# Work in the expert tile loop moved between the vector and scalar engines: rounding, result scaling and the per-expert weight copy

A Trainium2 kernel in raw Bass, reviewed for correctness before it was run.

## The reference

~~~python
import numpy as np
import jax
import jax.numpy as jnp
def _softmax(x, axis=-1):
    return jax.nn.softmax(x, axis=axis)
def _gelu(x):
    return jax.nn.gelu(x, approximate=True)
def _silu(x):
    return jax.nn.silu(x)
def _sigmoid(x):
    return jax.nn.sigmoid(x)
def _layernorm(x, axis=-1, eps=1e-05):
    m = jnp.mean(x, axis=axis, keepdims=True)
    v = jnp.var(x, axis=axis, keepdims=True)
    return (x - m) / jnp.sqrt(v + eps)
def _scatter_add(tgt, idx, src, axis=0):
    return tgt.at[idx].add(src)
def _segment_sum(src, seg, n):
    return jax.ops.segment_sum(src, seg, n)
kernel_name = 'mk_macaron_d1_jaxref_r8_d97eaf'
def setup_inputs(seed: int=0):
    np.random.seed(seed)
    _w = jnp.asarray
    def _L0_attn_setup():
        import jax, jax.numpy as jnp
        import numpy as np
        HIDDEN = 128
        TILE = 128
        key = jax.random.key(seed)
        ks = jax.random.split(key, 9)
        B, S, D = (2, 512, HIDDEN)
        s = 1.0 / np.sqrt(D)
        return {'batch': jax.random.normal(ks[0], (B, S, D), jnp.float32), 'Wq': jax.random.normal(ks[1], (D, D), jnp.float32) * s, 'bq': jax.random.normal(ks[2], (D,), jnp.float32) * 0.01, 'Wk': jax.random.normal(ks[3], (D, D), jnp.float32) * s, 'bk': jax.random.normal(ks[4], (D,), jnp.float32) * 0.01, 'Wv': jax.random.normal(ks[5], (D, D), jnp.float32) * s, 'bv': jax.random.normal(ks[6], (D,), jnp.float32) * 0.01, 'Wo': jax.random.normal(ks[7], (D, D), jnp.float32) * s, 'bo': jax.random.normal(ks[8], (D,), jnp.float32) * 0.01}
    _L0_attn_in = _L0_attn_setup()
    def _L0_ffn_setup():
        import jax, jax.numpy as jnp
        import numpy as np
        TOP_K = 2
        E = 8
        D = 128
        F = 256
        B, S = (2, 128)
        key = jax.random.key(seed)
        ks = jax.random.split(key, 8)
        sc = 0.02
        return {'x_bsD': jax.random.normal(ks[0], (B, S, D), dtype=jnp.float32), 'router_DE': jax.random.normal(ks[1], (D, E), dtype=jnp.float32) * sc, 'w_in_shared_FD': jax.random.normal(ks[2], (F, D), dtype=jnp.float32) * sc, 'w_out_shared_DF': jax.random.normal(ks[3], (D, F), dtype=jnp.float32) * sc, 'w_swiglu_FD': jax.random.normal(ks[4], (F, D), dtype=jnp.float32) * sc, 'w_in_eDF': jax.random.normal(ks[5], (E, D, F), dtype=jnp.float32) * sc, 'w_swiglu_eDF': jax.random.normal(ks[6], (E, D, F), dtype=jnp.float32) * sc, 'w_out_eFD': jax.random.normal(ks[7], (E, F, D), dtype=jnp.float32) * sc}
    _L0_ffn_in = _L0_ffn_setup()
    _d = {'L0_attn_batch': _L0_attn_in['batch'], 'L0_attn_Wq': _L0_attn_in['Wq'], 'L0_attn_bq': _L0_attn_in['bq'], 'L0_attn_Wk': _L0_attn_in['Wk'], 'L0_attn_bk': _L0_attn_in['bk'], 'L0_attn_Wv': _L0_attn_in['Wv'], 'L0_attn_bv': _L0_attn_in['bv'], 'L0_attn_Wo': _L0_attn_in['Wo'], 'L0_attn_bo': _L0_attn_in['bo'], 'L0_ffn_router_DE': _L0_ffn_in['router_DE'], 'L0_ffn_w_in_shared_FD': _L0_ffn_in['w_in_shared_FD'], 'L0_ffn_w_out_shared_DF': _L0_ffn_in['w_out_shared_DF'], 'L0_ffn_w_swiglu_FD': _L0_ffn_in['w_swiglu_FD'], 'L0_ffn_w_in_eDF': _L0_ffn_in['w_in_eDF'], 'L0_ffn_w_swiglu_eDF': _L0_ffn_in['w_swiglu_eDF'], 'L0_ffn_w_out_eFD': _L0_ffn_in['w_out_eFD']}
    _x0 = _d['L0_attn_batch']
    _d['L0_attn_batch'] = jax.random.normal(jax.random.fold_in(jax.random.key(seed), 1), (16, 512, 128), dtype=_x0.dtype)
    del _x0
    return _d
def reference(L0_attn_batch, L0_attn_Wq, L0_attn_bq, L0_attn_Wk, L0_attn_bk, L0_attn_Wv, L0_attn_bv, L0_attn_Wo, L0_attn_bo, L0_ffn_router_DE, L0_ffn_w_in_shared_FD, L0_ffn_w_out_shared_DF, L0_ffn_w_swiglu_FD, L0_ffn_w_in_eDF, L0_ffn_w_swiglu_eDF, L0_ffn_w_out_eFD):
    def _L0_attn_ref(batch, Wq, bq, Wk, bk, Wv, bv, Wo, bo):
        import jax, jax.numpy as jnp
        import numpy as np
        HIDDEN = 128
        TILE = 128
        B, S, D = batch.shape
        scale = 1.0 / np.sqrt(D)
        T = S // TILE
        q = batch @ Wq.T + bq
        k = batch @ Wk.T + bk
        v = batch @ Wv.T + bv
        k_t = k.reshape(B, T, TILE, D)
        v_t = v.reshape(B, T, TILE, D)
        scores = jnp.einsum('bqd,btkd->btqk', q, k_t) * scale
        w = jax.nn.softmax(scores, axis=-1)
        out = jnp.einsum('btqk,btkd->bqd', w, v_t)
        norm = w.sum(axis=-1).sum(axis=1)[..., None]
        out = out / (norm + 1e-06)
        return out @ Wo.T + bo
    def _L0_ffn_ref(x_bsD, router_DE, w_in_shared_FD, w_out_shared_DF, w_swiglu_FD, w_in_eDF, w_swiglu_eDF, w_out_eFD):
        import jax, jax.numpy as jnp
        import numpy as np
        TOP_K = 2
        E = 8
        D = 128
        F = 256
        B, S = (2, 128)
        b, s, d = x_bsD.shape
        x_aD = x_bsD.reshape(-1, d)
        a = x_aD.shape[0]
        scores_aE = x_aD @ router_DE
        topv_aK, topi_aK = jax.lax.top_k(scores_aE, TOP_K)
        masked_aE = jnp.full_like(scores_aE, -jnp.inf)
        masked_aE = masked_aE.at[jnp.arange(a)[:, None], topi_aK].set(topv_aK)
        gates_Ea = jax.nn.sigmoid(masked_aE.astype(jnp.float32)).astype(x_aD.dtype).T
        routed_in_EaD = x_aD[None, :, :] * gates_Ea[:, :, None]
        routed_in_EaD = jax.lax.stop_gradient(routed_in_EaD)
        mid_EaF = jnp.einsum('ead,edf->eaf', routed_in_EaD, w_in_eDF)
        sw_EaF = jnp.einsum('ead,edf->eaf', routed_in_EaD, w_swiglu_eDF)
        h_EaF = jax.nn.silu(mid_EaF) * sw_EaF
        out_EaD = jnp.einsum('eaf,efd->ead', h_EaF, w_out_eFD)
        shared_aF = jax.nn.silu(x_aD @ w_in_shared_FD.T) * (x_aD @ w_swiglu_FD.T)
        shared_out_aD = jax.lax.stop_gradient(shared_aF @ w_out_shared_DF.T)
        out_aD = shared_out_aD + jnp.sum(out_EaD, axis=0)
        return out_aD.reshape(b, s, d)
    x = L0_attn_batch
    x = x + 0.5 * _L0_ffn_ref(_layernorm(x, axis=-1), L0_ffn_router_DE, L0_ffn_w_in_shared_FD, L0_ffn_w_out_shared_DF, L0_ffn_w_swiglu_FD, L0_ffn_w_in_eDF, L0_ffn_w_swiglu_eDF, L0_ffn_w_out_eFD)
    x = x + _L0_attn_ref(_layernorm(x, axis=-1), L0_attn_Wq, L0_attn_bq, L0_attn_Wk, L0_attn_bk, L0_attn_Wv, L0_attn_bv, L0_attn_Wo, L0_attn_bo)
    x = x + 0.5 * _L0_ffn_ref(_layernorm(x, axis=-1), L0_ffn_router_DE, L0_ffn_w_in_shared_FD, L0_ffn_w_out_shared_DF, L0_ffn_w_swiglu_FD, L0_ffn_w_in_eDF, L0_ffn_w_swiglu_eDF, L0_ffn_w_out_eFD)
    return x
_drawn_inputs = setup_inputs
def setup_inputs(seed=0):
    import zlib
    import numpy as np
    out = dict(_drawn_inputs(seed))
    spreads = {}
    factors = {'L0_attn_bq': 8.0,
     'L0_attn_bk': 8.0,
     'L0_attn_bv': 5.242,
     'L0_attn_bo': 5.433,
     'L0_ffn_router_DE': 8.0,
     'L0_ffn_w_in_shared_FD': 6.836,
     'L0_ffn_w_out_shared_DF': 6.76,
     'L0_ffn_w_swiglu_FD': 6.826,
     'L0_ffn_w_in_eDF': 8.0,
     'L0_ffn_w_swiglu_eDF': 8.0,
     'L0_ffn_w_out_eFD': 8.0}
    for name, (base, spread) in spreads.items():
        noise = np.random.default_rng([zlib.crc32(name.encode()), seed]).standard_normal(out[name].shape)
        drawn = base * np.exp(spread * noise) if base else spread * noise
        out[name] = jnp.asarray(drawn.astype(out[name].dtype))
    for name, factor in factors.items():
        out[name] = (out[name] * factor).astype(out[name].dtype)
    return out
~~~

## The kernel before

This version passed the check below.

Parts that the change does not touch are left out, as marked.

~~~python
from contextlib import ExitStack
import concourse.bass as bass
from concourse import mybir
F32 = mybir.dt.float32
F32R = mybir.dt.float32r
BF16 = mybir.dt.bfloat16
I32 = mybir.dt.int32
U32 = mybir.dt.uint32
ACT = mybir.ActivationFunctionType
ALU = mybir.AluOpType
AXX = mybir.AxisListType.X
P = 128
BT = 4
TOPK = 2
EPS = 1e-5
ds = bass.ds
class Steps:
    def __init__(self, eng, sem, n=0):
        self.eng, self.sem, self.n = eng, sem, n
    def did(self, ins):
        ins.then_inc(self.sem, 1)
        self.n += 1
# ... lines 23 to 27 left out
def macaron(nc, batch, wq, bq, wk, bk, wv, bv, wo, bo, router, w_in_sh, w_out_sh, w_sw_sh,
            w_in_e, w_sw_e, w_out_e, out):
    B, S, D = batch.shape
    E, _, F = w_in_e.shape
    N = B * S
    T = N // P
    NB = T // BT
    W = BT * P
    G = S // P
    FC = F // P
    assert D == P and S == W and FC == 2 and E == 8
    CAP = N + 2 * P
    SLOTS = 8
    XB = 10
    NT = TOPK * T // 2 + E - 1
    NW = -(-NT // SLOTS)
    NTAB = NW * SLOTS
    DUMMY = 8
    assert NTAB - TOPK * T // 2 <= DUMMY
    AT_DEST, AT_GATE = D, D + 1
    ROW = D + 2
    PADS = TOPK * N
    SCALE = float(D) ** -0.5
    SENT = BT * TOPK * 16
    RB = 4
    AB = 3
    YBUFS = 4
    EARLY = 3
    WOVEN = 6
    LATE = EARLY + WOVEN
    GROUPS = [(0, 1), (1, 4), (4, 8), (8, 12), (12, 16)]
    LAST_OF = {hi - 1: g for g, (lo, hi) in enumerate(GROUPS)}
    FIRST_OF = {lo: g for g, (lo, hi) in enumerate(GROUPS)}
    x_t = batch.rearrange("b (j p) d -> p (b j) d", p=P)
    out_t = out.rearrange("b (j p) d -> p (b j) d", p=P)
    pairs = nc.dram_tensor("pairs", [E * CAP + DUMMY * 2 * P, ROW], F32).ap()
    results = nc.dram_tensor("results", [PADS + (E + DUMMY) * 2 * P, D], F32).ap()
    results_t = results[0:PADS, :].rearrange("(k t p) d -> p k t d", k=TOPK, p=P)
    with ExitStack() as ctx:
        def sb(name, shape, dt=F32, mem=ctx):
            return mem.enter_context(nc.sbuf_tensor(name, shape, dt))
        def sem(name):
            return ctx.enter_context(nc.semaphore(name))
        def sems(name, n):
            return [sem(f"{name}{i}") for i in range(n)]
        bank = [ctx.enter_context(nc.psum_tensor(f"bank{i}", [P, 512], F32)) for i in range(8)]
        X = sb("X", [P, T, D])
        XTR = sb("XTR", [P, N])
        WE = sb("WE", [P, E * 4 * F], F32R)
        WOE = sb("WOE", [P, E * FC * D])
        SHH = sb("SHH", [P, 2 * F], F32R)
        SHL = sb("SHL", [P, 2 * F], F32R)
        WOS = sb("WOS", [P, FC, D])
        WT = sb("WT", [P, 3, D])
        RT = sb("RT", [P, E])
# ... lines 83 to 109 left out
        SC = sb("SC", [P, BT, E])
        TOP = sb("TOP", [P, 2, BT, 8])
        TOPI = sb("TOPI", [P, BT, 8], U32)
        TNH = sb("TNH", [P, 2, BT, TOPK])
        HOT = sb("HOT", [P, BT, TOPK, E])
        HOTB = sb("HOTB", [P, BT + 2, E], BF16)
        CUMB = sb("CUMB", [P, BT, E], BF16)
        RANK = sb("RANK", [P, BT, E])
        PICK = sb("PICK", [P, BT, TOPK, E])
        POS = sb("POS", [P, RB, BT, TOPK], U32)
# ... lines 120 to 166 left out
        def pe_score(pe, n, xt):
            pe.wait_ge(k["xt_copied"], n + 1)
            if n:
                pe.wait_ge(k["topped"], n)
# ... lines 171 to 208 left out
        def pool_scatter(pool, n, buf, pay, sent):
# ... lines 210 to 212 left out
            for j in range(BT):
                for c in range(TOPK):
                    pool.indirect_dma_start(pairs, bass.IndirectOffsetOnAxis(ap=POS[:, buf, j, c:c + 1], axis=0),
                                            pay[:, c, j, :], None).then_inc(sent, 16)
        def dve_table_ends(dve, st, ffn):
            dve.wait_ge(k["rank_taken"], NB * (ffn + 1))
# ... lines 219 to 239 left out
        def dve_table_rows(dve, st):
# ... lines 241 to 257 left out
            st.settle()
            dve.tensor_copy(next_row[:, :], region[:, :]).then_inc(k["table_done"], 1)
        def dve_table(dve, st, ffn):
            dve_table_ends(dve, st, ffn)
            dve_table_experts(dve, st)
            dve_table_rows(dve, st)
        def sp_pad(sp, ffn):
# ... lines 265 to 268 left out
            for e in range(E):
                row = sp.snap(pads[e], min_val=e * CAP, max_val=e * CAP + N)
                sp.dma_start(pairs[ds(row, 2 * P), :].rearrange("(h p) r -> p h r", p=P), pad_rows[:, 2 * e:2 * e + 2, :]).then_inc(k["padded"], 16)
            sp.wait_ge(k["padded"], 16 * E * (ffn + 1))
        with ExitStack() as mem:
            PAY = sb("PAY1", [P, RB, TOPK, BT, ROW], mem=mem)
            XT1 = XTR[:, 0:RB * W].rearrange("p (r w) -> p r w", r=RB)
            XTH = sb("XTH1", [P, RB, W], F32R, mem=mem)
            XTL = sb("XTL1", [P, RB, W], F32R, mem=mem)
            SSG = sb("SSG1", [P, FC, W], mem=mem)
            HID = sb("HID1", [P, 3, FC * W], mem=mem)
# ... lines 280 to 282 left out
            SHT = sb("SHT", [P, 2 * F], mem=mem)
# ... lines 284 to 288 left out
            ST = sb("ST1", [P, T, 6], mem=mem)
            MV = sb("MV1", [P, T, 2], mem=mem)
            SD = sb("SD1", [P, T], mem=mem)
            RST = sb("RST1", [P, T], mem=mem)
# ... lines 293 to 317 left out
            def _(pool):
# ... lines 319 to 355 left out
                def scatter(n, c):
# ... lines 357 to 362 left out
                    pool.indirect_dma_start(
                        pairs, bass.IndirectOffsetOnAxis(ap=POS[:, b % RB, j, c:c + 1], axis=0),
                        PAY[:, b % RB, c, j, :], None).then_inc(scattered1[b % RB], 16)
                second(0)
                for n in range(NB * BT):
# ... lines 368 to 378 left out
            def _(act):
# ... lines 380 to 390 left out
                def copy(b):
                    act.wait_ge(k["xt_turned"], b + 1)
                    if b >= RB:
                        act.wait_ge(k["xt_split"], b - RB + 1)
                    act.activation(XT1[:, b % RB, :], bank[0][:, :], ACT.Copy).then_inc(k["xt_copied"], 1)
                def high(b):
                    if b >= RB:
                        act.wait_ge(k["up1"], b - RB + 1)
                    act.activation(XTH[:, b % RB, :], bank[0][:, :], ACT.Copy).then_inc(k["xt_high"], 1)
                def gate(b):
                    act.wait_ge(k["topped"], b + 1)
# ... lines 402 to 408 left out
                act.wait_ge(k["bias_loaded"], 8 * 16)
                act.activation(bq_s[:, :], bq_s[:, :], ACT.Copy, scale=SCALE).then_inc(act_s, 1)
                for i in range(-2, NB):
                    if 0 <= i + 1 < NB:
# ... lines 413 to 425 left out
                    if i == 6:
                        act.wait_ge(k["weights_loaded"], 48)
                        act.activation(WE[:, :].rearrange("p (e h f) -> p e h f", e=E, h=2)[:, :, 0, :],
                                       stage[:, :].rearrange("p (e f) -> p e f", e=E), ACT.Copy).then_inc(k["weights_high"], 1)
            @block.vector
            def _(dve):
# ... lines 432 to 457 left out
                def gate(b):
# ... lines 459 to 461 left out
                    dve.tensor_scalar(PAY[:, b % RB, :, :, AT_GATE:AT_GATE + 1],
                                      TNH[:, b % 2, :, :].rearrange("p j c -> p c j").unsqueeze(3),
                                      0.5, 0.5, ALU.mult, ALU.add).then_inc(k["gated"], 1)
                def low(b):
                    dve.wait_ge(k["xt_high"], b + 1)
# ... lines 467 to 495 left out
                def bias_weights():
                    dve.wait_ge(k["prep_done"], 3)
                    for n in range(3):
                        st.did(dve.tensor_copy(bias_part[:, n, :, :], bias_in[:, :, :]))
                        st.settle()
                        if n < 2:
                            st.did(dve.tensor_tensor(bias_in[:, :, :], bias_in[:, :, :], bias_part[:, n, :, :], ALU.subtract))
                            st.settle()
                    st.did(dve.tensor_scalar(bias_mask[:, 0, :, :], bias_part[:, 0, :, :], ident[0:3, 0:1], None, ALU.mult))
                    st.settle()
                    st.did(dve.scalar_tensor_tensor(out=bias_mask[:, 1, :, :], in0=bias_part[:, 1, :, :],
                                                    scalar=ident[0:3, 1:2], in1=bias_mask[:, 0, :, :],
                                                    op0=ALU.mult, op1=ALU.add))
                    st.settle()
                    st.did(dve.scalar_tensor_tensor(out=bias3[:, :, :], in0=bias_part[:, 2, :, :],
                                                    scalar=ident[0:3, 2:3], in1=bias_mask[:, 1, :, :],
                                                    op0=ALU.mult, op1=ALU.add))
                    st.settle()
                def weights_low(part):
                    dve.wait_ge(k["weights_high"], 1)
                    two = slice(part * E // 4, (part + 1) * E // 4)
                    we = WE[:, :].rearrange("p (e h f) -> p e h f", e=E, h=2)[:, two, :, :]
                    st.did(dve.tensor_tensor(we[:, :, 1, :], stage[:, :].rearrange("p (e f) -> p e f", e=E)[:, two, :],
                                             we[:, :, 0, :].bitcast(F32), ALU.subtract))
# ... lines 520 to 556 left out
            def _(pe):
                def up(b, c):
                    if b == 0:
                        if c == 0:
                            pe.wait_ge(k["prep_split"], 1)
                        else:
                            pe.wait_ge(k["prep_done"], 3)
                    pe.wait_ge(k["xt_split"], b + 1)
# ... lines 565 to 647 left out
        def act_kept_high(act, b, lo, KH):
            act.wait_ge(k["xt_copied"], NB + b + 1)
            if b >= lo + 2:
                act.wait_ge(k["up1"], NB - WOVEN + b - 1)
            act.activation(KH[:, b % 2, :], XTR[:, W * b:W * (b + 1)], ACT.Copy).then_inc(k["xt_high"], 1)
        def act_shared(act, lo, hi, KH, SSG):
            for i in range(lo - 2, hi - 1):
# ... lines 655 to 660 left out
        def dve_shared_step(dve, i, lo, hi, KH, KL, SSG, HID):
# ... lines 662 to 666 left out
            if lo <= i + 1 < hi:
                b = i + 1
                for c in range(FC):
                    dve.wait_ge(k[f"silu{c}"], NB - WOVEN + b + 1)
                    dve.tensor_tensor(HID[:, b % 2, c * W:(c + 1) * W], bank[3 + 2 * c][:, :], SSG[:, c, :], ALU.mult)\
                       .then_inc(k[f"hid{c}"], 1)
            if lo <= i < hi:
                dve.wait_ge(k["down"], NB - WOVEN + i + 1)
                dve.scalar_tensor_tensor(out=x_block(i), in0=bank[6][:, :].rearrange("p (j d) -> p j d", d=D),
                                         scalar=0.5, in1=x_block(i), op0=ALU.mult, op1=ALU.add)\
                   .then_inc(k["shared_added"], 1)
        def experts(ffn):
            done = NT * ffn
            with ExitStack() as own:
                mem = ctx if ffn else own
                XS = sb(f"XS{ffn}", [P, XB, 2, ROW], mem=mem)
                YO = sb(f"YO{ffn}", [P, XB, 2, D], mem=mem)
                XG = sb(f"XG{ffn}", [P, 2, 2, D], mem=mem)
                XSH = sb(f"XSH{ffn}", [P, 2, 2 * P], F32R, mem=mem)
                XSL = sb(f"XSL{ffn}", [P, 2, 2 * P], F32R, mem=mem)
                WX = sb(f"WX{ffn}", [P, 2, 2, 2 * F], F32R, mem=mem)
                SG = sb(f"SG{ffn}", [P, 2, FC * 2 * P], mem=mem)
                HT = sb(f"HT{ffn}", [P, 2, FC * 2 * P], mem=mem)
                halves = 2 * WOVEN if ffn else 0
                ALL = NT + halves
                past = NT * ffn
                gap = NT / (halves + 1)
                tile_at, half_at = [], []
                for i in range(NT):
                    if len(half_at) < halves and i >= gap * (len(half_at) + 1):
                        half_at.append(len(tile_at))
                        tile_at.append(None)
                    tile_at.append(i)
                def is_half(n):
                    return tile_at[n] is None
                def halves_to(n):
                    return half_at.index(n) + 1
                def half_of(n):
                    return EARLY + half_at.index(n) // 2, half_at.index(n) % 2
                def half_x(n):
                    b, h = half_of(n)
                    return XTR[:, W * b + 2 * P * h:W * b + 2 * P * (h + 1)]
                def slot(i):
                    return (done + i) % XB
                def turns(i):
                    return (done + i) // XB
                class Numbers:
                    def __init__(self, eng, name):
                        self.eng = eng
                        self.words = [eng.alloc_register(f"{name}_word{ffn}_{i}") for i in range(2)]
                        self.numbers = [eng.alloc_register(f"{name}_expert{ffn}_{i}") for i in range(4)]
                    def load_word(self, r):
                        self.eng.reg_load(self.words[r % 2], words_of[0:1, r:r + 1])
                    def unpack(self, i):
                        n = self.numbers[i % 4]
                        self.eng.reg_alu(n, self.words[i // SLOTS % 2], 3 * (i % SLOTS), ALU.logical_shift_right)
                        self.eng.reg_alu(n, n, E - 1, ALU.bitwise_and)
                    def ahead(self, i):
                        if i % SLOTS == 0:
                            self.load_word(i // SLOTS)
                        self.unpack(i)
                    def expert(self, i):
                        return self.eng.snap(self.numbers[i % 4], min_val=0, max_val=E - 1)
                @block.vector
                def _(dve):
                    dve.wait_ge(k["table_done"], ffn + 1)
                    no = Numbers(dve, "dve")
                    def weights(n):
                        i = tile_at[n]
                        e = no.expert(i)
                        dve.tensor_copy(WX[:, n % 2, :, :].rearrange("p h f -> p (h f)"),
                                        WE[:, ds(e * 4 * F, 4 * F)]).then_inc(k["e_weights"], 1)
                    def product(n):
                        dve.wait_ge(k["e_silu"], past + n + 1)
                        dve.wait_ge(k["e_up1"], past + n + 1)
                        dve.tensor_tensor(HT[:, n % 2, :], bank[4 + n % 2][:, :], SG[:, n % 2, :], ALU.mult)\
                           .then_inc(k["e_hid"], 1)
                    def low(n):
                        dve.wait_ge(k["xs_high"], past + n + 1)
                        x = half_x(n) if is_half(n) else bank[tile_at[n] % 2][:, 0:2 * P]
                        dve.tensor_tensor(XSL[:, n % 2, :], x, XSH[:, n % 2, :].bitcast(F32),
                                          ALU.subtract).then_inc(k["xs_low"], 1)
                    def half_add(n):
                        b, h = half_of(n)
                        dve.wait_ge(k["e_down"], past + n + 1)
                        half = X[:, BT * b + 2 * h:BT * b + 2 * h + 2, :]
                        dve.scalar_tensor_tensor(out=half, in0=bank[6 + n % 2][:, 0:2 * D].rearrange("p (j d) -> p j d", d=D),
                                                 scalar=0.5, in1=half, op0=ALU.mult, op1=ALU.add)\
                           .then_inc(k["half_added"], 1)
                    no.ahead(0)
                    dve.wait_ge(xs_loaded[slot(0)], 16 * (turns(0) + 1))
                    weights(0)
                    for i in range(-2, ALL):
                        if 0 <= i:
                            product(i)
                        if i + 3 < ALL and not is_half(i + 3):
                            no.ahead(tile_at[i + 3])
                        if i + 2 < ALL:
                            low(i + 2)
                            if i + 2 and not is_half(i + 2):
                                weights(i + 2)
                        elif ffn and i == ALL - 2:
                            dve_shared_step(dve, LATE - 2, LATE, NB, KH, KL, None, None)
                        if 0 <= i - 1 and is_half(i - 1):
                            half_add(i - 1)
                @block.gpsimd
                def _(pool):
                    for i in range(NT):
                        u = slot(i)
                        pool.wait_ge(k["e_out"], done + i + 1)
                        for j in range(2):
                            pool.indirect_dma_start(
                                results, bass.IndirectOffsetOnAxis(ap=XS[:, u, j, AT_DEST:AT_DEST + 1].bitcast(U32), axis=0),
                                YO[:, u, j, :], None).then_inc(y_sent[u], 16)
                @block.sync
                def _(sp):
                    rows = [sp.alloc_register(f"row{ffn}_{i}") for i in range(SLOTS)]
                    sp.wait_ge(k["table_done"], ffn + 1)
                    for r in range(NW):
                        sp.reg_load(rows, row_of[0:1, r * SLOTS:(r + 1) * SLOTS])
                        if r == 0:
                            sp.wait_ge(k["shared_added"], NB + EARLY if ffn else NB)
                            sent = scattered2 if ffn else scattered1
                            for n, s in enumerate(sent):
                                sp.wait_ge(s, SENT * len(range(n, NB, len(sent))))
                        for u in range(min(SLOTS, NT - r * SLOTS)):
                            row = sp.snap(rows[u], min_val=0, max_val=E * CAP + (DUMMY - 1) * 2 * P)
                            i = r * SLOTS + u
                            if turns(i):
                                sp.wait_ge(y_sent[slot(i)], 32 * turns(i))
                            sp.dma_start(XS[:, slot(i), :, :], pairs[ds(row, 2 * P), :].rearrange("(j p) r -> p j r", p=P))\
                                .then_inc(xs_loaded[slot(i)], 16)
                @block.scalar
                def _(act):
                    def scale(i, j):
                        if j == 0:
                            act.wait_ge(xs_loaded[slot(i)], 16 * (turns(i) + 1))
                        act.activation(XG[:, i % 2, j, :], XS[:, slot(i), j, 0:D], ACT.Copy,
                                       scale=XS[:, slot(i), j, AT_GATE:AT_GATE + 1]).then_inc(k["xs_scaled"], 1)
                    def high(n):
                        if is_half(n):
                            b, h = half_of(n)
                            act.wait_ge(k["xt_copied"], NB * ffn + b + 1)
                            if n >= 2:
                                act.wait_ge(k["e_up1"], past + n - 1)
                            act.activation(XSH[:, n % 2, :], half_x(n), ACT.Copy).then_inc(k["xs_high"], 1)
                        else:
                            i = tile_at[n]
                            act.wait_ge(k["xs_turned"], done + i + 1)
                            act.activation(XSH[:, n % 2, :], bank[i % 2][:, 0:2 * P], ACT.Copy).then_inc(k["xs_high"], 1)
                    def send(n):
                        i = tile_at[n]
                        act.wait_ge(k["e_down"], past + n + 1)
                        if turns(i):
                            act.wait_ge(y_sent[slot(i)], 32 * turns(i))
                        act.activation(YO[:, slot(i), :, :].rearrange("p j d -> p (j d)"), bank[6 + n % 2][:, 0:2 * D],
                                       ACT.Copy, scale=0.5).then_inc(k["e_out"], 1)
                    scale(0, 0)
                    scale(0, 1)
                    for i in range(-2, ALL + 1):
                        if 0 <= i < ALL:
                            act.wait_ge(k["e_up0"], past + i + 1)
                            act.activation(SG[:, i % 2, :], bank[2 + i % 2][:, :], ACT.Silu).then_inc(k["e_silu"], 1)
                        gated = i + 3 < ALL and not is_half(i + 3)
                        if gated:
                            scale(tile_at[i + 3], 0)
                        if i + 2 < ALL:
                            high(i + 2)
                        elif ffn and i < ALL:
                            act_kept_high(act, LATE + i + 2 - ALL, LATE, KH)
                        if gated:
                            scale(tile_at[i + 3], 1)
                        if 0 <= i - 1 < ALL and not is_half(i - 1):
                            send(i - 1)
                @block.tensor
                def _(pe):
                    pe.wait_ge(k["table_done"], ffn + 1)
                    no = Numbers(pe, "pe")
                    def up(n):
                        hi, lo = XSH[:, n % 2, :], XSL[:, n % 2, :]
                        pe.wait_ge(k["xs_low"], past + n + 1)
                        if is_half(n):
                            wh, wl = SHH[:, :], SHL[:, :]
                        else:
                            pe.wait_ge(k["e_weights"], done + tile_at[n] + 1)
                            wh, wl = WX[:, n % 2, 0, :], WX[:, n % 2, 1, :]
                        for g in range(2):
                            for c in range(FC):
                                w = slice(g * F + c * P, g * F + (c + 1) * P)
                                ps = bank[2 + 2 * g + n % 2][:, c * 2 * P:(c + 1) * 2 * P]
                                pe.matmul(ps, wl[:, w], hi, start=True, stop=False)
                                pe.matmul(ps, wh[:, w], lo, start=False, stop=False)
                                mm = pe.matmul(ps, wh[:, w], hi, start=False, stop=True)
                            mm.then_inc(k[f"e_up{g}"], 1)
                    def turn(n):
                        i = tile_at[n]
                        pe.wait_ge(k["xs_scaled"], 2 * (done + i) + 2)
                        for j in range(2):
                            mm = pe.transpose(chunk(bank[i % 2], j), XG[:, i % 2, j, :], ident[:, :])
                        mm.then_inc(k["xs_turned"], 1)
                    def down(n):
                        e = None if is_half(n) else no.expert(tile_at[n])
                        pe.wait_ge(k["e_hid"], past + n + 1)
                        if n >= 2 and is_half(n - 2):
                            pe.wait_ge(k["half_added"], halves_to(n - 2))
                        elif n >= 2:
                            pe.wait_ge(k["e_out"], done + tile_at[n - 2] + 1)
                        for j in range(2):
                            for c in range(FC):
                                w = WOS[:, c, :] if is_half(n) else WOE[:, ds(e * FC * D + c * D, D)]
                                mm = pe.matmul(chunk(bank[6 + n % 2], j),
                                               HT[:, n % 2, (2 * c + j) * P:(2 * c + j + 1) * P],
                                               w, start=(c == 0), stop=(c == FC - 1))
                        mm.then_inc(k["e_down"], 1)
                    no.ahead(0)
                    for i in range(-2, ALL + 1):
                        if 0 <= i < ALL:
                            up(i)
                            if i + 1 < ALL and not is_half(i + 1):
                                no.ahead(tile_at[i + 1])
                        if i + 2 < ALL and not is_half(i + 2):
                            turn(i + 2)
                        if 0 <= i - 1 < ALL:
                            down(i - 1)
        experts(0)
        with ExitStack() as mem:
            PAY = sb("PAY2", [P, AB, TOPK, BT, ROW], mem=mem)
            Y2 = sb("Y2", [P, 2, TOPK, BT, D], mem=mem)
            AN = sb("AN", [P, 2, BT, D], mem=mem)
            AXT = sb("AXT", [P, 2, W], mem=mem)
            QT = sb("QT", [P, 2, W], mem=mem)
            KT = sb("KT", [P, 2, W], mem=mem)
            V = sb("V", [P, 2, G, D], mem=mem)
            PR = sb("PR", [P, 2, BT, W], mem=mem)
            PT = sb("PT", [P, 2, W], mem=mem)
            NM = sb("NM", [P, 2, BT, G], mem=mem)
            SUM = sb("SUM", [P, 2, BT, G], mem=mem)
            WR = sb("WR", [P, BT, G], mem=mem)
            WS = sb("WS", [P, BT, G], mem=mem)
            WN = sb("WN", [P, BT, 1], mem=mem)
            WG = sb("WG", [P, BT, G], mem=mem)
            SA = sb("SA", [P, BT, 6], mem=mem)
            MA = sb("MA", [P, 4, BT, 2], mem=mem)
            LA = sb("LA", [P, BT], mem=mem)
            RA = sb("RA", [P, 4, BT], mem=mem)
            NA = sb("NA", [P, 4, BT], mem=mem)
            SR = sb("SR", [P, BT, 6], mem=mem)
            MR = sb("MR", [P, 4, BT, 2], mem=mem)
            LR = sb("LR", [P, BT], mem=mem)
            RR = sb("RR", [P, 4, BT], mem=mem)
            GE = sb("GE", [P, 2, BT, TOPK], mem=mem)
            KH = sb("KHa", [P, EARLY, W], F32R, mem=mem)
            KL = sb("KLa", [P, EARLY, W], F32R, mem=mem)
            SSG = sb("SSGa", [P, FC, W], mem=mem)
            EARLY_BANKS = ((4, 5), (0, 6))
            HID = Y2[:, :, :, :, :].rearrange("p b c j d -> p b (c j d)")
            @block.sync
            def _(sp):
                for u, s in enumerate(y_sent):
                    sp.wait_ge(s, 32 * len(range(u, NT, XB)))
                for b in range(NB):
# ... lines 928 to 934 left out
            def _(pool):
# ... lines 936 to 951 left out
                def scatter(b, j):
# ... lines 953 to 957 left out
                    for c in range(TOPK):
                        pool.indirect_dma_start(pairs, bass.IndirectOffsetOnAxis(ap=POS[:, b % AB, j, c:c + 1], axis=0),
                                                PAY[:, b % AB, c, j, :], None).then_inc(scattered2[b % AB], 16)
                for i in range(-8, NB):
                    if 0 <= i < NB:
# ... lines 963 to 975 left out
            def _(dve):
                st = Steps(dve, vec, vec_at[0])
                dve.wait_ge(k["table_done"], 1)
                def moments_a(b):
                    dve.wait_ge(k["a_added"], b + 1)
# ... lines 981 to 987 left out
                def shift(b):
                    dve.wait_ge(k["a_rstd"], b + 1)
                    dve.scalar_tensor_tensor(out=NA[:, b % 4, :], in0=MA[:, b % 4, :, 0], scalar=-1.0, in1=RA[:, b % 4, :],
                                             op0=ALU.mult, op1=ALU.mult).then_inc(k["a_shift"], 1)
                def maximum(b, a):
                    dve.wait_ge(s_made[a], b + 1)
                    dve.tensor_reduce(NM[:, b % 2, a, :], bank[4 + a % 2][:, :].rearrange("p (g c) -> p g c", c=P),
                                      AXX, ALU.max, negate=True).then_inc(m_ready[a], 1)
                def weigh(b):
# ... lines 997 to 1000 left out
                    st.settle()
                    st.did(dve.tensor_tensor(WS[:, :, :], WR[:, :, :], sm, ALU.mult))
                    st.settle()
                    st.did(dve.tensor_reduce(WN[:, :, :], WS[:, :, :].unsqueeze(2), AXX, ALU.add))
                    st.settle()
                    st.did(dve.scalar_tensor_tensor(out=WS[:, :, :], in0=WN[:, :, :].to_broadcast([P, BT, G]), scalar=1e-6,
                                                    in1=sm, op0=ALU.add, op1=ALU.mult))
                    st.settle()
                    dve.reciprocal(WG[:, :, :], WS[:, :, :]).then_inc(k["weighed"], 1)
                def scale(b, h):
                    dve.wait_ge(k["weighed"], b + 1)
                    e4 = PR[:, b % 2, 2 * h:2 * h + 2, :].rearrange("p a (g c) -> p (a g) c", c=P)
                    w4 = WG[:, 2 * h:2 * h + 2, :].rearrange("p a g -> p (a g)")
                    dve.tensor_tensor(e4, e4, w4.unsqueeze(2).to_broadcast([P, 2 * G, P]), ALU.mult)\
                       .then_inc(scaled[h], 1)
                def update(b):
# ... lines 1017 to 1029 left out
                def norm(b):
# ... lines 1031 to 1033 left out
                    for j in range(BT):
                        ins = dve.scalar_tensor_tensor(out=PAY[:, b % AB, 0, j:j + 1, 0:D], in0=x_tile(b, j),
                                                       scalar=MR[:, b % 4, j, 0:1],
                                                       in1=RR[:, b % 4, j:j + 1].unsqueeze(2).to_broadcast([P, 1, D]),
                                                       op0=ALU.subtract, op1=ALU.mult)
                    ins.then_inc(k["normed"], 1)
                def top(b):
# ... lines 1041 to 1043 left out
                def gate(b):
                    dve.wait_ge(k["gate_raw"], NB + b + 1)
                    st.did(dve.tensor_scalar(GE[:, b % 2, :, :], GE[:, b % 2, :, :], 1.0, None, ALU.add))
                    st.settle()
                    dve.reciprocal(PAY[:, b % AB, :, :, AT_GATE:AT_GATE + 1],
# ... lines 1049 to 1055 left out
                def early_product(b, c):
                    dve.wait_ge(k[f"silu{c}"], NB + b + 1)
                    dve.tensor_tensor(HID[:, b % 2, c * W:(c + 1) * W], bank[EARLY_BANKS[c][1]][:, :], SSG[:, c, :],
                                      ALU.mult).then_inc(k[f"hid{c}"], 1)
                def early_add(b):
                    dve.wait_ge(k["down"], NB + b + 1)
                    dve.scalar_tensor_tensor(out=x_block(b), in0=bank[7][:, :].rearrange("p (j d) -> p j d", d=D),
                                             scalar=0.5, in1=x_block(b), op0=ALU.mult, op1=ALU.add)\
                       .then_inc(k["shared_added"], 1)
                for i in range(-3, NB + 3):
# ... lines 1066 to 1111 left out
            def _(act):
                act.preload_act_table_set("natural_log_exp_and_others")
                def deviation_a(b):
# ... lines 1115 to 1118 left out
                    act.wait_ge(k["a_log"], b + 1)
                    act.activation(RA[:, b % 4, :], LA[:, :], ACT.Exp, scale=-0.5).then_inc(k["a_rstd"], 1)
                def normalise(b):
                    act.wait_ge(k["a_shift"], b + 1)
# ... lines 1123 to 1128 left out
                def copy_turned(b):
                    act.wait_ge(k["a_turned"], b + 1)
                    if b >= 2:
                        act.wait_ge(k["v_made"], b - 1)
                    act.activation(AXT[:, b % 2, :], bank[0][:, :], ACT.Copy).then_inc(k["a_copied"], 1)
                def query(b):
                    act.wait_ge(k["q_made"], b + 1)
# ... lines 1136 to 1161 left out
                def copy_probs(b, a):
# ... lines 1163 to 1165 left out
                    elif b:
                        act.wait_ge(av_made[a + 2], b)
                    act.activation(PT[:, a % 2, :], bank[6 + a % 2][:, :], ACT.Copy).then_inc(p_copied[a], 1)
                def deviation_r(b):
                    act.wait_ge(k["r_stats"], b + 1)
# ... lines 1171 to 1173 left out
                    act.wait_ge(k["r_log"], b + 1)
                    act.activation(RR[:, b % 4, :], LR[:, :], ACT.Exp, scale=-0.5).then_inc(k["r_rstd"], 1)
                def copy_kept(b):
                    act.wait_ge(k["xt_turned"], NB + b + 1)
                    act.activation(XTR[:, W * b:W * (b + 1)], bank[3][:, :], ACT.Copy).then_inc(k["xt_copied"], 1)
                def gate(b):
                    act.wait_ge(k["topped"], NB + b + 1)
# ... lines 1181 to 1184 left out
                def early_high(b):
                    act.wait_ge(k["xt_copied"], NB + b + 1)
                    act.activation(KH[:, b, :], XTR[:, W * b:W * (b + 1)], ACT.Copy).then_inc(k["xt_high"], 1)
                for i in range(-3, NB + 2):
                    if i == NB:
# ... lines 1190 to 1230 left out
            def _(pe):
# ... lines 1232 to 1242 left out
                def key(b):
                    pe.wait_ge(k["a_copied"], b + 1)
                    if b >= 4:
                        pe.wait_ge(k["xt_copied"], NB + b - 3)
                    elif b >= 2:
                        pe.wait_ge(k["v_ready"], b - 1)
# ... lines 1249 to 1252 left out
                def value(b):
# ... lines 1254 to 1256 left out
                    else:
                        pe.wait_ge(k["xt_copied"], NB + b - 2)
                    pe.matmul(bank[3][:, :].rearrange("p (j d) -> p j d", d=D), ones[0:3, :],
                              bias3[:, 0:1, :].to_broadcast([3, BT, D]), start=True, stop=False)
# ... lines 1261 to 1294 left out
                def turn_kept(b):
                    if b + 2 < NB:
                        pe.wait_ge(k["v_ready"], b + 3)
                    else:
                        pe.wait_ge(k["xt_copied"], NB + b)
                    pe_turn(pe, NB + b, PAY[:, b % AB, :, :, :], bank[3])
                def route(b):
# ... lines 1302 to 1370 left out
        KH = sb("KHf", [P, 2, W], F32R)
        KL = sb("KLf", [P, 2, W], F32R)
        experts(1)
        with ExitStack() as mem:
            YF = sb("YF", [P, YBUFS, TOPK, BT, D], mem=mem)
            SSG = sb("SSGf", [P, FC, W], mem=mem)
            HID = sb("HIDf", [P, 2, FC * W], mem=mem)
# ... lines 1378 to 1421 left out
_INS = ["L0_attn_batch", "L0_attn_Wq", "L0_attn_bq", "L0_attn_Wk", "L0_attn_bk", "L0_attn_Wv", "L0_attn_bv",
        "L0_attn_Wo", "L0_attn_bo", "L0_ffn_router_DE", "L0_ffn_w_in_shared_FD", "L0_ffn_w_out_shared_DF",
        "L0_ffn_w_swiglu_FD", "L0_ffn_w_in_eDF", "L0_ffn_w_swiglu_eDF", "L0_ffn_w_out_eFD"]
def kernel(**inputs):
# ... lines 1426 to 1430 left out
    for name in _INS:
        a = np.ascontiguousarray(inputs[name])
        arrays[name] = a
        args.append(nc.dram_tensor(name, a.shape, mybir.dt.from_np(a.dtype), kind="ExternalInput").ap())
    shape = arrays["L0_attn_batch"].shape
    args.append(nc.dram_tensor("out", shape, F32, kind="ExternalOutput").ap())
# ... lines 1437 to 1440 left out
~~~

## The change

The change rebalances the expert loop. The vector engine now makes the rounded high part of each tile (`high`) and scales the expert output into `YO` (`send`). The scalar engine takes over the copy of each tile's expert weights from `WE` to `WX`, with its own `Numbers` registers to decode the expert index. Each engine keeps its place in the software pipeline, so the PSUM reads go to the vector engine and the long SBUF-to-SBUF copy goes to the scalar engine.

~~~diff
--- before.py
+++ after.py
@@ -728,20 +728,29 @@
                     def expert(self, i):
                         return self.eng.snap(self.numbers[i % 4], min_val=0, max_val=E - 1)
                 @block.vector
                 def _(dve):
-                    dve.wait_ge(k["table_done"], ffn + 1)
-                    no = Numbers(dve, "dve")
-                    def weights(n):
-                        i = tile_at[n]
-                        e = no.expert(i)
-                        dve.tensor_copy(WX[:, n % 2, :, :].rearrange("p h f -> p (h f)"),
-                                        WE[:, ds(e * 4 * F, 4 * F)]).then_inc(k["e_weights"], 1)
                     def product(n):
                         dve.wait_ge(k["e_silu"], past + n + 1)
                         dve.wait_ge(k["e_up1"], past + n + 1)
                         dve.tensor_tensor(HT[:, n % 2, :], bank[4 + n % 2][:, :], SG[:, n % 2, :], ALU.mult)\
                            .then_inc(k["e_hid"], 1)
+                    def high(n):
+                        if is_half(n):
+                            b, h = half_of(n)
+                            dve.wait_ge(k["xt_copied"], NB * ffn + b + 1)
+                            dve.tensor_copy(XSH[:, n % 2, :], half_x(n)).then_inc(k["xs_high"], 1)
+                        else:
+                            i = tile_at[n]
+                            dve.wait_ge(k["xs_turned"], done + i + 1)
+                            dve.tensor_copy(XSH[:, n % 2, :], bank[i % 2][:, 0:2 * P]).then_inc(k["xs_high"], 1)
+                    def send(n):
+                        i = tile_at[n]
+                        dve.wait_ge(k["e_down"], past + n + 1)
+                        if turns(i):
+                            dve.wait_ge(y_sent[slot(i)], 32 * turns(i))
+                        dve.tensor_scalar(YO[:, slot(i), :, :].rearrange("p j d -> p (j d)"), bank[6 + n % 2][:, 0:2 * D],
+                                          0.5, None, ALU.mult).then_inc(k["e_out"], 1)
                     def low(n):
                         dve.wait_ge(k["xs_high"], past + n + 1)
                         x = half_x(n) if is_half(n) else bank[tile_at[n] % 2][:, 0:2 * P]
                         dve.tensor_tensor(XSL[:, n % 2, :], x, XSH[:, n % 2, :].bitcast(F32),
@@ -752,24 +761,20 @@
                         half = X[:, BT * b + 2 * h:BT * b + 2 * h + 2, :]
                         dve.scalar_tensor_tensor(out=half, in0=bank[6 + n % 2][:, 0:2 * D].rearrange("p (j d) -> p j d", d=D),
                                                  scalar=0.5, in1=half, op0=ALU.mult, op1=ALU.add)\
                            .then_inc(k["half_added"], 1)
-                    no.ahead(0)
-                    dve.wait_ge(xs_loaded[slot(0)], 16 * (turns(0) + 1))
-                    weights(0)
-                    for i in range(-2, ALL):
-                        if 0 <= i:
+                    for i in range(-2, ALL + 1):
+                        if 0 <= i < ALL:
                             product(i)
-                        if i + 3 < ALL and not is_half(i + 3):
-                            no.ahead(tile_at[i + 3])
                         if i + 2 < ALL:
+                            high(i + 2)
                             low(i + 2)
-                            if i + 2 and not is_half(i + 2):
-                                weights(i + 2)
                         elif ffn and i == ALL - 2:
                             dve_shared_step(dve, LATE - 2, LATE, NB, KH, KL, None, None)
                         if 0 <= i - 1 and is_half(i - 1):
                             half_add(i - 1)
+                        elif 0 <= i - 1:
+                            send(i - 1)
                 @block.gpsimd
                 def _(pool):
                     for i in range(NT):
                         u = slot(i)
@@ -802,43 +807,33 @@
                         if j == 0:
                             act.wait_ge(xs_loaded[slot(i)], 16 * (turns(i) + 1))
                         act.activation(XG[:, i % 2, j, :], XS[:, slot(i), j, 0:D], ACT.Copy,
                                        scale=XS[:, slot(i), j, AT_GATE:AT_GATE + 1]).then_inc(k["xs_scaled"], 1)
-                    def high(n):
-                        if is_half(n):
-                            b, h = half_of(n)
-                            act.wait_ge(k["xt_copied"], NB * ffn + b + 1)
-                            if n >= 2:
-                                act.wait_ge(k["e_up1"], past + n - 1)
-                            act.activation(XSH[:, n % 2, :], half_x(n), ACT.Copy).then_inc(k["xs_high"], 1)
-                        else:
-                            i = tile_at[n]
-                            act.wait_ge(k["xs_turned"], done + i + 1)
-                            act.activation(XSH[:, n % 2, :], bank[i % 2][:, 0:2 * P], ACT.Copy).then_inc(k["xs_high"], 1)
-                    def send(n):
-                        i = tile_at[n]
-                        act.wait_ge(k["e_down"], past + n + 1)
-                        if turns(i):
-                            act.wait_ge(y_sent[slot(i)], 32 * turns(i))
-                        act.activation(YO[:, slot(i), :, :].rearrange("p j d -> p (j d)"), bank[6 + n % 2][:, 0:2 * D],
-                                       ACT.Copy, scale=0.5).then_inc(k["e_out"], 1)
+                    act.wait_ge(k["table_done"], ffn + 1)
+                    no = Numbers(act, "act")
+                    def weights(n):
+                        e = no.expert(tile_at[n])
+                        if n >= 2:
+                            act.wait_ge(k["e_up1"], past + n - 1)
+                        act.activation(WX[:, n % 2, :, :].rearrange("p h f -> p (h f)"), WE[:, ds(e * 4 * F, 4 * F)], ACT.Copy)\
+                           .then_inc(k["e_weights"], 1)
+                    no.ahead(0)
                     scale(0, 0)
                     scale(0, 1)
-                    for i in range(-2, ALL + 1):
+                    for i in range(-2, ALL):
                         if 0 <= i < ALL:
                             act.wait_ge(k["e_up0"], past + i + 1)
                             act.activation(SG[:, i % 2, :], bank[2 + i % 2][:, :], ACT.Silu).then_inc(k["e_silu"], 1)
                         gated = i + 3 < ALL and not is_half(i + 3)
                         if gated:
                             scale(tile_at[i + 3], 0)
-                        if i + 2 < ALL:
-                            high(i + 2)
-                        elif ffn and i < ALL:
+                        if i + 2 < ALL and not is_half(i + 2):
+                            weights(i + 2)
+                        elif ffn and i + 2 >= ALL:
                             act_kept_high(act, LATE + i + 2 - ALL, LATE, KH)
                         if gated:
+                            no.ahead(tile_at[i + 3])
                             scale(tile_at[i + 3], 1)
-                        if 0 <= i - 1 < ALL and not is_half(i - 1):
-                            send(i - 1)
                 @block.tensor
                 def _(pe):
                     pe.wait_ge(k["table_done"], ffn + 1)
                     no = Numbers(pe, "pe")
~~~

## The check

The check is the build for the chip, then a run in the instruction-level simulator with its race detector on. The run must end, and the outputs must be finite and agree with the reference within bounds. The ways it can end:

A. it passes
B. a data race: two accesses to the same memory (SBUF, PSUM or DRAM) that nothing orders, a PSUM bank conflict among them
C. a semaphore race: a wait that different increments can meet, or an increment or clear that is not ordered with a wait and can change what the wait sees
D. deadlock or hang: instructions wait on each other for ever, whether the build finds the cycle, the simulator stops, or the run times out
E. NaN or inf turns up in an output or on the way
F. wrong values: finite, but they differ from the reference by more than the check allows
G. a read of memory that was never written or still holds another tile's data, or an access out of bounds
H. the build refuses the kernel: no space, an operand or instruction that the hardware rules do not allow, or a check of the builder such as low-precision accumulation
I. the chip stops the program with an error

## The review, before the run

Numbers: NT = 71. ALL = 71 for ffn 0 and 83 for ffn 1. `XG`, `XSH`, `XSL`, `WX`, `SG` and `HT` each have two buffers.

**XSH.** DVE `high(n)` overwrites the buffer that PE `up(n-2)` read. `product(n-2)`, earlier in the same DVE trip, waits `e_up1 >= past+n-1`. The dropped wait for half tiles is therefore covered. `low(n)` waits `xs_high` on its own engine. Safe.

**WX.** ACT `weights(n)` waits `e_up1 >= past+n-1` for n >= 2, so `up(n-2)` has finished. For n = 0 and 1, `scale(0, 0)` has already waited `xs_loaded`. That covers the earlier phase's buffers in the same space, as the old DVE wait did. PE waits `e_weights`. Safe.

**WE and words_of, now read by ACT.** Both are written by DVE before `table_done`, and ACT now waits for that. The register for position i+3 is unpacked one trip before use, and four registers rotate. Safe.

**Banks 6 and 7, YO.** `send` waits `e_down` and `y_sent`. `down(n)` waits `e_out` for n-2. DVE now runs to `ALL + 1`, so the last `send` happens. Safe.

**Banks 0 and 1.** `turn(i+2)` follows `up(i)`, which waited `xs_low` for position i. Both DVE reads of the old contents are therefore over. Safe.

**SG, HT.** `xs_low` of position i follows `product(i-2)` on DVE, and `up(i)` follows `down(i-2)` on PE. Unchanged.

**Deadlock.** `up(i)` needs `low(i)` and `weights(i)`, both from trip i-2. `turn(i+2)` needs `scale` from trip i-1. `send(i-1)` needs `down(i-1)` and, once its slot is reused, the earlier `y_sent`. No cycle. The tail calls to `act_kept_high` still run at i = ALL-2 and ALL-1.

**Numerics.** The high part is still written as F32R and subtracted from the same source. Multiplying by 0.5 is the same on either engine.

**XG, the place that deserves the least trust.** ACT `scale(i, j)` writes `XG[:, i % 2, j, :]`, and PE `turn` reads it by `pe.transpose(..., XG[:, i % 2, j, :], ...)`. `scale` waits only for `xs_loaded`; it has no wait of its own for the old buffer to be free.

Before the change, ACT's `high` waited `xs_turned >= done+i+1`, and this also guarded the reuse of `XG`. That wait now sits on DVE, so ACT waits on `xs_turned` nowhere.

- In trips i >= 0, ACT waits `e_up0 >= past+i+1`. PE issues `turn(i+1)` before `up(i)`, so the buffer that `scale` of position i+3 overwrites has been read. The steady state is covered, and halves only add distance.
- In trips i = -2 and -1 there is no `e_up0` wait. ACT runs `scale(0,0)`, `scale(0,1)`, `scale(1,0)`, `weights(0)`, `scale(1,1)`, then at i = -1 `scale(2,0)`, `weights(1)`, `scale(2,1)`.
- Tile 2 uses `XG[:, 0]`, which `turn(0)` reads. `weights(0)` and `weights(1)` skip their wait because n < 2.
- `xs_loaded[slot(2)]` comes from an SP DMA that depends on the table, the scatters and older `y_sent` counts, never on `turn(0)`.

No semaphore path leads from `turn(0)` to `scale(2, 0)`. The roughly thousand-element weight copy between them probably gives the transpose time to finish, but that is timing and not order. The architecture overview of the Trainium skill says that engines run independently and are ordered only by semaphores. This is an unordered write after read on SBUF, and it appears first at the start of `experts(0)`. A wait on `xs_turned` before `scale` reuses a buffer would close it.

Chances: A 6%, B 86%, C 2%, D 2%, E 0.5%, F 1%, G 1%, H 1%, I 0.5%.

Forecast: B

## The result

The version failed with a data race.

~~~text
RaceCondition: Single-core race (core 0)
WRITE(XG0) without proper synchronization with prior op READ(XG0) which is PE instruction #492, but this WRITE is only synchronized with PE instructions through #491.
Prior Instruction I-5709 :  PE Matmult wait:S[xs_scaled]>=2 out=[dt.float32@bank0_set:[[512, 128], [1, 128]]] in=[dt.float32@ident_set:[[128, 128], [1, 128]], dt.float32@XG0_set:[[512, 128], [1, 128]]] start_tensor_calc=True stop_tensor_calc=True is_transpose=True tile_size=(128, 128) tile_position=(0, 0) 
Current Instruction I-4369 : ACT Activation wait:S[xs_loaded2]>=16 out=[dt.float32@XG0_set:[[512, 128], [1, 128]]] in=[dt.float32@XS0_set+520:[[2600, 128], [1, 128]], 0, dt.float32@XS0_set+649:[[2600, 128], [1, 1]], 0] func=ActivationFunctionType.Copy  update:S[xs_scaled]++1
~~~

## The repair

A later version passed the same check. Against the failing version:

~~~diff
--- before.py
+++ after.py
@@ -800,18 +800,20 @@
                             if turns(i):
                                 sp.wait_ge(y_sent[slot(i)], 32 * turns(i))
                             sp.dma_start(XS[:, slot(i), :, :], pairs[ds(row, 2 * P), :].rearrange("(j p) r -> p j r", p=P))\
                                 .then_inc(xs_loaded[slot(i)], 16)
                 @block.scalar
                 def _(act):
                     def scale(i, j):
                         if j == 0:
                             act.wait_ge(xs_loaded[slot(i)], 16 * (turns(i) + 1))
+                            if i >= 2:
+                                act.wait_ge(k["xs_turned"], done + i - 1)
                         act.activation(XG[:, i % 2, j, :], XS[:, slot(i), j, 0:D], ACT.Copy,
                                        scale=XS[:, slot(i), j, AT_GATE:AT_GATE + 1]).then_inc(k["xs_scaled"], 1)
                     act.wait_ge(k["table_done"], ffn + 1)
                     no = Numbers(act, "act")
                     def weights(n):
                         e = no.expert(tile_at[n])
                         if n >= 2:
                             act.wait_ge(k["e_up1"], past + n - 1)
                         act.activation(WX[:, n % 2, :, :].rearrange("p h f -> p (h f)"), WE[:, ds(e * 4 * F, 4 * F)], ACT.Copy)\
~~~

## Why

**The fault.** `XG` has two buffers, chosen by tile parity. ACT writes them in `scale`, through `act.activation(XG[:, i % 2, j, :], ...)`. PE reads them in `turn`, through `mm = pe.transpose(chunk(bank[i % 2], j), XG[:, i % 2, j, :], ident[:, :])`. Tile 2 therefore overwrites what tile 0's transposes read, and ACT must know that those transposes are done.

`scale` never carried a wait of its own for that. In the passing version the order came from ACT's `high(0)`, whose line `act.wait_ge(k["xs_turned"], done + i + 1)` ran in trip -2. `scale(2, 0)` came after it on the same engine, in trip -1. The change moved `high` to DVE, and the wait went with it. After that, nothing ACT runs in `experts` waits on `xs_turned`.

**The order of events after the change.** ACT issues `scale(0, 0)` and `scale(0, 1)`. Trip -2 then issues `scale(1, 0)`, `weights(0)` and `scale(1, 1)`. Trip -1 begins with `scale(2, 0)`.

- The `e_up0` wait is guarded by `if 0 <= i < ALL`, so neither trip has it.
- `weights(0)` skips its `e_up1` wait, because `n >= 2` is false.
- `scale(2, 0)` waits only for its own load.

Nothing on this path depends on `turn(0)`.

**The tool's message matches.** The PE instruction waits `xs_scaled>=2`, which is `2 * (done + i) + 2` for tile 0 with `done` 0. It is a transpose that reads `XG0` at offset 0, which is buffer 0 with j = 0. The ACT instruction waits `xs_loaded2>=16`, so it uses slot 2 for the first time. `ROW` is 130, so slot 2 of `XS0` starts at 2 × 260 = 520, and its gate lies at 520 + 129 = 649. Both offsets are printed. The pair is `turn(0)` and `scale(2, 0)` of `experts(0)`.

**Why later trips are covered.** In trip i >= 0, ACT has waited on `e_up0`, which the first group of `up(i)` raises. PE issues `turn(i+1)` in trip i-1, before `up(i)`. The tile two before the one at position i+3 sits at position i+1 or earlier, so it has been turned.

**The repair.** It adds `if i >= 2:` and `act.wait_ge(k["xs_turned"], done + i - 1)` under `j == 0`. For tile 2 in `experts(0)` the value is 1.

`turn` increments `xs_turned` on the last of its two transposes, so the count covers both halves of the buffer. The j = 1 write follows on the same engine and inherits the wait. Tiles 0 and 1 need no such wait, because no earlier tile of the phase used their buffers.

This is a real semaphore order and not merely a quieter checker. It adds no cycle. In the loop's PE code `turn(0)` comes first, after the `table_done` wait and a register load, and waits for the two scales of tile 0, which ACT has already issued. From tile 3 on, the `e_up0` wait of the same trip already implies the new one. Both lines of the repair serve the fault, and the later version passed.

**What is not settled.** The report names one race. By the same reading, j = 1 of tile 2 in `experts(0)` and tile 2 of `experts(1)` were exposed as well; not run. The evidence does not say which PE instruction #491 is, nor whether the values would have come out wrong.

## On a chip

It could do harm: if PE were late, `scale(2, 0)` would replace the first 128 of tile 0's 256 rows before they were transposed, and tile 0 would get wrong values that nothing in the printed code would notice. Between `scale(0, 1)` and `scale(2, 0)` ACT runs `scale(1, 0)`, a `weights(0)` of 1024 elements per partition and `scale(1, 1)`, and waits for two loads, which gives PE some time, but nothing guarantees that it is enough. This rests on the code and on the skill's architecture overview, which calls unsynchronised concurrent access to one memory a real hazard; no run on a chip is shown.

## The review in hindsight

The review was right about the letter, the buffer and the pair of instructions. The deciding step was to ask what else the moved wait had ordered: "Before the change, ACT's `high` waited `xs_turned >= done+i+1`, and this also guarded the reuse of `XG`." It then split the loop into trips i >= 0, which `e_up0` covers, and trips -2 and -1, which have no such wait. Listing ACT's instructions in order gave tile 2 against `turn(0)`. The remedy it proposed is the one the repair uses.

One safe line was loosely argued. It says that `WE` and `words_of` "Both are written by DVE before `table_done`". The high half of `WE` is written by ACT itself, in the branch `if i == 6:`, and DVE's `weights_low` writes only the low half. The conclusion still fits the later version, which passed.

## What to carry to other kernels

When an instruction moves to another engine, list every wait that moves with it, and ask which later writes on the old engine relied on that wait for a buffer that the moved instruction does not mention. Then check the first trips of a software pipeline on their own. A wait guarded by `0 <= i` or `n >= 2` can cover the steady state and leave the first reuse of a two-deep buffer unordered.
